# A change to a kernel

A Trainium2 kernel in Tile for eight cores. Each change is traced through the code before it is run; then its result is given, and at the end why.

## The inputs

From the reference program:

~~~python
kernel_name = 'mk_xattn_ffn_d1_seqx_r4_16de3d'
~~~

The reference program's inputs, by name, type and shape, before any split over the cores:

~~~text
x: bfloat16 [4, 512, 512]
ctx_2048: bfloat16 [4, 1024, 512]
mask_1xSxS2_ff0: bfloat16 [1, 512, 1024]
L0_xattn_Wq: bfloat16 [512, 2048]
L0_xattn_bq: bfloat16 [2048]
L0_xattn_Wk: bfloat16 [512, 512]
L0_xattn_bk: bfloat16 [512]
L0_xattn_Wv: bfloat16 [512, 512]
L0_xattn_bv: bfloat16 [512]
L0_xattn_Wo: bfloat16 [2048, 512]
L0_xattn_qn_w: bfloat16 [128]
L0_xattn_kn_w: bfloat16 [128]
L0_ffn_w_gate: bfloat16 [2048, 512]
L0_ffn_w_up: bfloat16 [2048, 512]
L0_ffn_w_down: bfloat16 [512, 2048]
~~~

## The kernel

This version passes the check below.

~~~python
import math
from contextlib import ExitStack
import concourse.bass as bass
import concourse.tile as tile
from concourse import mybir
from concourse.libnrt import (
    PhysicalAddress,
    get_dma_mask_from_physical,
    logical_to_physical_core_id,
)
from concourse.masks import make_identity
F32 = mybir.dt.float32
BF16 = mybir.dt.bfloat16
I32 = mybir.dt.int32
I16 = mybir.dt.int16
ALU = mybir.AluOpType
ACT = mybir.ActivationFunctionType
AX = mybir.AxisListType
ENG = mybir.EngineType
GROUPS = [list(range(8))]
MAGIC = 12582912.0
BMAGIC = 192.0
FFN_ELEMS = 2048 * 512
W_LIMIT = 4.0
M_LIMIT = 20.0
VW = 130
VOFF = 2048
KVW = VOFF + 16 * VW
PARTS = [(0, 256), (256, 384), (384, 512)]
def input_shard_spec():
    ab = ("core_a", "core_b")
    all8 = ("core_a", "core_b", "hbm")
    return {
        "x": (ab, "hbm", None),
        "ctx_2048": (ab, "hbm", None),
        "mask_1xSxS2_ff0": (None, "hbm", None),
        "L0_ffn_w_gate": (all8, None),
        "L0_ffn_w_up": (all8, None),
        "L0_ffn_w_down": (None, all8),
    }
def kernel(tc: tile.TileContext, ins: dict, outs: list) -> None:
    nc = tc.nc
    x, ctx, mask = ins["x"], ins["ctx_2048"], ins["mask_1xSxS2_ff0"]
    Wq, Wk, Wv, Wo = (ins["L0_xattn_" + n] for n in ("Wq", "Wk", "Wv", "Wo"))
    bq, bk, bv = (ins["L0_xattn_" + n] for n in ("bq", "bk", "bv"))
    qn, kn = ins["L0_xattn_qn_w"], ins["L0_xattn_kn_w"]
    wg, wu, wd = (ins["L0_ffn_" + n] for n in ("w_gate", "w_up", "w_down"))
    out = outs[0]
    with ExitStack() as es:
        cp = es.enter_context(tc.tile_pool(name="const", bufs=1))
        wp = es.enter_context(tc.tile_pool(name="work", bufs=2))
        ps = es.enter_context(tc.tile_pool(name="ps", bufs=1, space=bass.MemoryType.PSUM))
        def ps_s():
            return ps.tile([128, 2, 512], F32, name="s", tag="s", bufs=2)
        def ps_o(shape=(128, 512), dt=F32):
            return ps.tile(list(shape), dt, name="o", tag="o", bufs=3)
        def ps_t(shape=(128, 8, 128), dt=BF16):
            return ps.tile(list(shape), dt, name="t", tag="t", bufs=1)
        def w2k(name):
            return wp.tile([128, 4, 256], BF16, name=name, tag="pe", bufs=4)
        def pm2k(name):
            return wp.tile([128, 4, 256], BF16, name=name, tag="pm", bufs=3)
        def f4k(shape, name):
            return wp.tile(list(shape), F32, name=name, tag="f4", bufs=4)
        def t1k(shape, name):
            return wp.tile(list(shape), BF16, name=name, tag="t1", bufs=4)
        es.enter_context(tc.manual_schedule(engines={ENG.PE, ENG.Activation, ENG.DVE}))
        wk_s = cp.tile([128, 4, 512], BF16, name="wk_s")
        wv_s = cp.tile([128, 4, 512], BF16, name="wv_s")
        x_n = cp.tile([128, 2, 512], BF16, name="x_n")
        wq_s = cp.tile([128, 4, 2048], BF16, name="wq_s", tag="b16")
        m_n = cp.tile([128, 2, 2, 512], BF16, name="m_n", tag="m4")
        w_n = [cp.tile([128, 1024], BF16, name=f"w_n{i}") for i in range(3)]
        vec_n = cp.tile([26, 128], BF16, name="vec_n")
        def row(v):
            return v[:].rearrange("(h d) -> h d", d=128)
        ctxT = cp.tile([128, 4, 512], BF16, name="ctxT", tag="cT")
        em = cp.tile([128, 8, 256], BF16, name="em", tag="c4")
        nc.scalar.dma_start(out=vec_n[16:20, :], in_=row(bk))
        nc.scalar.dma_start(out=vec_n[24:25, :], in_=row(qn))
        nc.scalar.dma_start(out=vec_n[25:26, :], in_=row(kn))
        nc.gpsimd.dma_start(out=vec_n[0:16, :], in_=row(bq))
        nc.gpsimd.dma_start(out=vec_n[20:24, :], in_=row(bv))
        nc.scalar.preload_act_table_set("natural_log_exp_and_others")
        for c in range(4):
            nc.sync.dma_start(out=wk_s[:, c, :], in_=Wk[c * 128:(c + 1) * 128, :])
            nc.sync.dma_start_transpose(out=ctxT[:, c, :], in_=ctx[0, :, c * 128:(c + 1) * 128])
        nc.sync.dma_start(out=wv_s[:], in_=Wv[:, :].rearrange("(c p) n -> p c n", p=128))
        nc.sync.dma_start(out=x_n[:], in_=x[0, :, :].rearrange("(t p) n -> p t n", p=128))
        wq_v = Wq[:, :].rearrange("(c p) n -> p c n", p=128)
        def load_wq(g):
            nc.sync.dma_start(out=wq_s[:, :, g * 512:(g + 1) * 512], in_=wq_v[:, :, g * 512:(g + 1) * 512])
        load_wq(0)
        nc.sync.dma_start_transpose(out=w_n[0][:].rearrange("p (c f) -> p c f", c=4), in_=wg[:, :])
        nc.sync.dma_start_transpose(out=w_n[1][:].rearrange("p (c f) -> p c f", c=4), in_=wu[:, :])
        nc.sync.dma_start_transpose(out=w_n[2][:].rearrange("p (j d) -> p j d", j=2), in_=wd[:, :])
        load_wq(1)
        half = nc.sync.partition_id() % 2
        for b, lo in enumerate((half * 512, (1 - half) * 512)):
            nc.sync.dma_start_transpose(out=em[:, b * 4:(b + 1) * 4, :], in_=mask[0, :, bass.ds(lo, 512)])
        for g in range(2, 4):
            load_wq(g)
        m_v = mask[0, :, :].rearrange("(t p) e -> p t e", p=128)
        nc.sync.dma_start(out=m_n[:, :, 0, :], in_=m_v[:, :, bass.ds(half * 512, 512)])
        nc.sync.dma_start(out=m_n[:, :, 1, :], in_=m_v[:, :, bass.ds((1 - half) * 512, 512)])
        ident = cp.tile([128, 128], BF16, name="ident")
        make_identity(nc, ident[:])
        onesm = cp.tile([128, 128], BF16, name="onesm")
        nc.vector.memset(onesm[:], 1.0 / 128.0)
        onesf = cp.tile([128, 128], F32, name="onesf")
        nc.vector.memset(onesf[:], 1.0)
        neghalf = cp.tile([128, 1], F32, name="neghalf")
        nc.vector.memset(neghalf[:], -0.5)
        eps6 = cp.tile([128, 1], F32, name="eps6")
        nc.vector.memset(eps6[:], 1e-6)
        eps5 = cp.tile([128, 1], F32, name="eps5")
        nc.vector.memset(eps5[:], 1e-5)
        magic = cp.tile([128, 1], F32, name="magic")
        nc.vector.memset(magic[:], MAGIC)
        lnsc = cp.tile([128, 1], F32, name="lnsc")
        nc.vector.memset(lnsc[:], -0.5 * math.log(128.0))
        kv = [cp.tile([128, KVW], BF16, name=f"kv{i}") for i in range(2)]
        def kT(j):
            return kv[j][:, 0:2048].rearrange("p (g e) -> p g e", g=4)
        def vv(j):
            return kv[j][:, VOFF:KVW].rearrange("p (t g c) -> p t g c", t=4, g=4)
        nc.gpsimd.memset(vv(0)[:, :, :, 128:130], 1.0)
        warm = ps_t((128, 128), F32)
        def warm_up(n):
            for _ in range(n):
                nc.tensor.matmul(warm[:], lhsT=onesm[:], rhs=onesm[:], start=True, stop=True)
        warm_up(21)
        st = cp.tile([128, 2, 6], F32, name="st")
        mv = cp.tile([128, 2, 2], F32, name="mv")
        rs = cp.tile([128, 2], F32, name="rs")
        xl = cp.tile([128, 2, 512], BF16, name="xl")
        wqk = cp.tile([128, 1], F32, name="wqk")
        vec = cp.tile([128, 26], F32, name="vec")
        def x_stats(t):
            nc.vector.bn_stats(out=st[:, t, :], in_=x_n[:, t, :])
            nc.vector.bn_aggr(out=mv[:, t, :], in_=st[:, t, :])
        def x_rstd():
            nc.scalar.activation(out=rs[:], in_=mv[:, :, 1], func=ACT.Ln, bias=eps5[:], scale=1.0)
            nc.scalar.activation(out=rs[:], in_=rs[:], func=ACT.Exp, scale=-0.5)
        ksq = cp.tile([128, 4, 512], BF16, name="ksq", tag="b6")
        xT = cp.tile([128, 4, 256], BF16, name="xT")
        kps = {}
        def k_proj(c):
            for g in (2, 3, 0, 1):
                if c == 0:
                    kps[g] = ps_s()[:, 0, :] if g < 2 else ps_o()[:]
                nc.tensor.matmul(kps[g], lhsT=wk_s[:, c, g * 128:(g + 1) * 128], rhs=ctxT[:, c, :], start=(c == 0), stop=(c == 3))
        def k_store(g):
            s = kps.pop(g)
            nc.scalar.activation(out=ksq[:, g, :], in_=s, func=ACT.Square, bias=vec[:, 16 + g:17 + g], scale=1.0)
            nc.vector.tensor_scalar(out=kT(0)[:, g, :], in0=s, scalar1=vec[:, 16 + g:17 + g], scalar2=wqk[:], op0=ALU.add, op1=ALU.mult)
        krs = {}
        def k_ssq(gp):
            ss = ps_t((128, 8), F32)
            for j in range(8):
                g, t = gp * 2 + j // 4, j % 4
                nc.tensor.matmul(ss[:, j:j + 1], lhsT=ksq[:, g, t * 128:(t + 1) * 128], rhs=onesm[:, 0:1], start=True, stop=True)
            kl = wp.tile([128, 8], F32, name="kl", tag="nl", bufs=3)
            nc.scalar.activation(out=kl[:], in_=ss[:], func=ACT.Ln, bias=eps6[:], scale=1.0)
            kr = wp.tile([128, 8], BF16, name="kr", tag="nr", bufs=3)
            nc.scalar.activation(out=kr[:], in_=kl[:], func=ACT.Exp, bias=lnsc[:], scale=-0.5)
            krs[gp] = kr
        def k_mul(gp):
            kr = krs.pop(gp)
            bc = ps_s()
            for j in range(8):
                nc.tensor.matmul(bc[:, j // 4, (j % 4) * 128:(j % 4 + 1) * 128], lhsT=kr[:, j:j + 1].broadcast_to([128, 128]), rhs=ident[:], start=True, stop=True)
            kk = kv[0][:, gp * 1024:(gp + 1) * 1024]
            nc.vector.tensor_mul(out=kk, in0=bc[:].rearrange("p a b -> p (a b)"), in1=kk)
        def v_proj(t):
            s = ps_o()
            for c in range(4):
                nc.tensor.matmul(s[:], lhsT=ctxT[:, c, t * 128:(t + 1) * 128], rhs=wv_s[:, c, :], start=(c == 0), stop=(c == 3))
            sv = s[:].rearrange("p (g d) -> p g d", g=4)
            nc.scalar.copy(out=vv(0)[:, t, :, 0:128], in_=sv)
        def xl_norm(t):
            nc.vector.tensor_scalar(out=xl[:, t, :], in0=x_n[:, t, :], scalar1=mv[:, t, 0:1], scalar2=rs[:, t:t + 1], op0=ALU.subtract, op1=ALU.mult)
        def xl_transpose():
            tp = ps_o((128, 4, 256), BF16)
            for t in range(2):
                for c in range(4):
                    nc.tensor.transpose(tp[:, c, t * 128:(t + 1) * 128], xl[:, t, c * 128:(c + 1) * 128], ident[:])
            nc.vector.tensor_copy(out=xT[:], in_=tp[:])
        wst = cp.tile([128, 3], F32, name="wst")
        def w_sum(i):
            if i == 0:
                wabs = w2k("wabs")
                nc.scalar.activation(out=wabs[:].rearrange("p a b -> p (a b)"), in_=w_n[i][:], func=ACT.Abs, accum_out=wst[:, i:i + 1])
            else:
                nc.vector.tensor_reduce(out=wst[:, i:i + 1], in_=w_n[i][:], axis=AX.X, op=ALU.add, apply_absolute_value=True)
        def exp_mask(b):
            emb = em[:, :, b * 128:(b + 1) * 128]
            nc.scalar.activation(out=emb, in_=emb, func=ACT.Exp)
        for c in range(4):
            k_proj(c)
            if c == 2:
                vt = ps_t((128, 26))
                nc.tensor.transpose(vt[:], vec_n[:], ident[0:26, 0:26])
                nc.vector.tensor_copy(out=vec[:], in_=vt[:])
                nc.vector.tensor_mul(out=wqk[:], in0=vec[:, 24:25], in1=vec[:, 25:26])
        for g in (2, 3, 0, 1):
            k_store(g)
        x_stats(0)
        x_stats(1)
        v_proj(0)
        k_ssq(1)
        v_proj(1)
        k_ssq(0)
        x_rstd()
        k_mul(1)
        v_proj(2)
        v_proj(3)
        xl_norm(0)
        xl_norm(1)
        xl_transpose()
        k_mul(0)
        exp_mask(0)
        w_sum(0)
        w_sum(1)
        w_sum(2)
        QT = cp.tile([128, 16, 256], BF16, name="QT", tag="b8a")
        qbs, sqs, qrs, late = {}, {}, {}, []
        def q_half(g, jp):
            if jp == 0:
                if g == 2:
                    late.append(cp.tile([128, 2, 4, 256], BF16, name="qb23", tag="cT"))
                qbs[g] = late[0][:, g - 2, :, :] if g >= 2 else pm2k("qb")[:]
            qb = qbs[g]
            q = ps_o((128, 2, 256))
            for j in range(2):
                h = g * 4 + jp * 2 + j
                for c in range(4):
                    nc.tensor.matmul(q[:, j, :], lhsT=wq_s[:, c, h * 128:(h + 1) * 128], rhs=xT[:, c, :], start=(c == 0), stop=(c == 3))
            for j in range(2):
                h = g * 4 + jp * 2 + j
                if g == 3 and jp == 0:
                    nc.vector.tensor_scalar_add(out=qb[:, jp * 2 + j, :], in0=q[:, j, :], scalar1=vec[:, h:h + 1])
                else:
                    nc.scalar.activation(out=qb[:, jp * 2 + j, :], in_=q[:, j, :], func=ACT.Identity, bias=vec[:, h:h + 1], scale=1.0)
        def q_square(g):
            sq = w2k("sq")
            eng = nc.gpsimd if g >= 2 else nc.vector
            eng.tensor_mul(out=sq[:], in0=qbs[g], in1=qbs[g])
            sqs[g] = sq
        def q_proj(g):
            q_half(g, 0)
            q_half(g, 1)
            q_square(g)
        def q_ssq(g):
            sq = sqs.pop(g)
            ss = ps_t((128, 8), F32)
            for j in range(8):
                nc.tensor.matmul(ss[:, j:j + 1], lhsT=sq[:, j // 2, (j % 2) * 128:(j % 2 + 1) * 128], rhs=onesm[:, 0:1], start=True, stop=True)
            ql = wp.tile([128, 8], F32, name="ql", tag="nl", bufs=3)
            nc.scalar.activation(out=ql[:], in_=ss[:], func=ACT.Ln, bias=eps6[:], scale=1.0)
            qr = wp.tile([128, 8], BF16, name="qr", tag="nr", bufs=3)
            nc.scalar.activation(out=qr[:], in_=ql[:], func=ACT.Exp, scale=-0.5)
            qrs[g] = qr
        def q_mul(g):
            qr = qrs.pop(g)
            bc = ps_s()
            for j in range(8):
                nc.tensor.matmul(bc[:, j // 4, (j % 4) * 128:(j % 4 + 1) * 128], lhsT=qr[:, j:j + 1].broadcast_to([128, 128]), rhs=ident[:], start=True, stop=True)
            nc.vector.tensor_mul(out=QT[:, g * 4:(g + 1) * 4, :], in0=bc[:].rearrange("p a (b c) -> p (a b) c", b=2), in1=qbs.pop(g))
        def q_mul_half(g, j2):
            qr = qrs[g]
            bc = ps_t((128, 512), F32)
            for j in range(4):
                nc.tensor.matmul(bc[:, j * 128:(j + 1) * 128], lhsT=qr[:, j2 * 4 + j:j2 * 4 + j + 1].broadcast_to([128, 128]), rhs=ident[:], start=True, stop=True)
            nc.vector.tensor_mul(out=QT[:, g * 4 + j2 * 2:g * 4 + j2 * 2 + 2, :], in0=bc[:].rearrange("p (b c) -> p b c", b=2), in1=qbs[g][:, j2 * 2:j2 * 2 + 2, :])
        q_proj(0)
        exp_mask(1)
        with tc.collective(replica_groups=GROUPS, shared_outs=[kv[1][:]], sems=1, alternate_barrier_sems=True) as cc:
            for arm in tc.SwitchCoreId([ENG.Pool], n=128):
                me = arm.pa.phys
                other = me ^ 1
                pa = PhysicalAddress.from_phys(other)
                cc.remote_dma(kv[1][:], kv[0][:], remote_sem=cc.sems[0], pid=pa.pnc, routing_id=pa.rid, dma_engine_mask=get_dma_mask_from_physical(me, other))
            cc.wait_inc(cc.sems[0], 16, acquire=[kv[1][:]])
        wall = cp.tile([128, 8, 3], F32, name="wall")
        with tc.collective(replica_groups=GROUPS, shared_outs=[wall[:]], sems=1) as cc:
            inc = cc.remote_dma_broadcast_einops(wall[:], wst[:], remote_sem=cc.sems[0], repeat="R p f -> S p R f")
            cc.wait_inc(cc.sems[0], inc, acquire=[wall[:]])
        mx = cp.tile([128, 2, 512], BF16, name="mx", tag="s2")
        rmx = cp.tile([128, 3], F32, name="rmx")
        bad = cp.tile([128, 3], BF16, name="bad")
        cnt = cp.tile([128, 1], F32, name="cnt")
        flag = cp.tile([128, 1], I32, name="flag")
        def bound_check():
            yield
            for t in range(2):
                nc.vector.tensor_scalar(out=mx[:].rearrange("p t e -> p (t e)"), in0=m_n[:, t, :, :].rearrange("p b e -> p (b e)"), scalar1=1.0, scalar2=-3.0e38, op0=ALU.mult, op1=ALU.max, accum_out=rmx[:, t:t + 1])
                yield
            nc.vector.tensor_copy(out=rmx[:, 2:3], in_=wqk[:])
            yield
            nc.vector.tensor_mul(out=rmx[:], in0=rmx[:], in1=rmx[:])
            yield
            nc.vector.tensor_scalar(out=bad[:, 0:2], in0=rmx[:, 0:2], scalar1=M_LIMIT * M_LIMIT, scalar2=None, op0=ALU.is_gt)
            yield
            nc.vector.tensor_scalar(out=bad[:, 2:3], in0=rmx[:, 2:3], scalar1=W_LIMIT * W_LIMIT, scalar2=None, op0=ALU.is_gt)
            yield
            bt = ps_o((128, 3), F32)
            nc.tensor.matmul(bt[:], lhsT=onesm[:], rhs=bad[:], start=True, stop=True)
            yield
            nc.vector.tensor_reduce(out=cnt[:], in_=bt[:], axis=AX.X, op=ALU.max)
            yield
            nc.vector.tensor_scalar(out=flag[:], in0=cnt[:], scalar1=0.0, scalar2=None, op0=ALU.is_gt)
        chk = bound_check()
        def step(it):
            next(it, None)
        step(chk)
        q_proj(1)
        q_ssq(0)
        q_half(2, 0)
        q_mul(0)
        q_half(2, 1)
        q_square(2)
        q_ssq(1)
        wsum = cp.tile([128, 3], F32, name="wsum")
        wmean = cp.tile([128, 3], F32, name="wmean")
        wscale = cp.tile([128, 3], F32, name="wscale")
        wsend = cp.tile([128, 2048], BF16, name="wsend", tag="b6")
        wsend_d = cp.tile([128, 1024], BF16, name="wsend_d")
        wb = [cp.tile([128, 1024], BF16, name=f"wb{i}") for i in range(3)]
        def w_total():
            nc.vector.tensor_reduce(out=wsum[:], in_=wall[:].rearrange("p r f -> p f r"), axis=AX.X, op=ALU.add)
        def w_means():
            wtp = ps_t((128, 3), F32)
            nc.tensor.matmul(wtp[:], lhsT=onesf[:], rhs=wsum[:], start=True, stop=True)
            nc.vector.tensor_scalar(out=wmean[:], in0=wtp[:], scalar1=1.0 / FFN_ELEMS, scalar2=1e-5, op0=ALU.mult, op1=ALU.max)
            nc.vector.reciprocal(out=wscale[:], in_=wmean[:])
        def w_round(i):
            nc.gpsimd.tensor_scalar(out=wb[i][:], in0=w_n[i][:], scalar1=wscale[:, i:i + 1], scalar2=BMAGIC, op0=ALU.mult, op1=ALU.add)
        def w_clip(i):
            nc.vector.tensor_scalar(out=wb[i][:], in0=wb[i][:], scalar1=BMAGIC + 1.0, scalar2=BMAGIC - 1.0, op0=ALU.min, op1=ALU.max)
        def w_store(i):
            dst = wsend[:, i * 1024:(i + 1) * 1024] if i < 2 else wsend_d[:]
            nc.vector.tensor_scalar_sub(out=dst, in0=wb[i][:], scalar1=BMAGIC)
        OT = cp.tile([128, 32, 128], BF16, name="OT", tag="b8b")
        xqT = cp.tile([128, 2, 4, 128], BF16, name="xqT")
        x1s = [cp.tile([128, 512], F32, name=f"x1_{t}") for t in range(2)]
        agus = [cp.tile([128, 2], F32, name=f"agu_{t}") for t in range(2)]
        def scal(name):
            return wp.tile([128, 1], F32, name=name, tag=name, bufs=2)
        xos = {}
        def wo_part(t, lo, hi, first=0, last=16):
            if lo == first:
                xos[t] = ps_t((128, 512), F32)[:] if t == 0 else ps_s()[:, 0, :] if last == 8 else ps_o()[:]
            for h in range(lo, hi):
                nc.tensor.matmul(xos[t], lhsT=OT[:, h * 2 + t, :], rhs=wo_s[:, h, :], start=(h == first), stop=(h == last - 1), skip_group_check=True)
        xqs = {}
        def ln2(t, off, base):
            x1, agu = x1s[t], agus[t]
            nc.vector.tensor_add(out=x1[:], in0=xos.pop(t), in1=base)
            yield
            st2 = wp.tile([128, 6], F32, name="st2")
            mv2 = wp.tile([128, 2], F32, name="mv2")
            nc.vector.bn_stats(out=st2[:], in_=x1[:])
            yield
            nc.vector.bn_aggr(out=mv2[:], in_=st2[:])
            yield
            d = f4k((128, 512), "d")
            if off:
                nc.gpsimd.tensor_scalar(out=d[:], in0=x1[:], scalar1=mv2[:, 0:1], scalar2=None, op0=ALU.subtract)
            else:
                nc.vector.tensor_scalar_sub(out=d[:], in0=x1[:], scalar1=mv2[:, 0:1])
            v2, zr = scal("v2"), scal("zr")
            nc.vector.tensor_scalar(out=v2[:], in0=mv2[:, 1:2], scalar1=1.0 + 1e-6, scalar2=1e-11, op0=ALU.mult, op1=ALU.add)
            nc.gpsimd.tensor_tensor(out=zr[:], in0=v2[:], in1=neghalf[:], op=ALU.pow)
            yield
            am, qs = scal("am"), scal("qs")
            nc.vector.tensor_reduce(out=am[:], in_=d[:], axis=AX.X, op=ALU.max, apply_absolute_value=True)
            yield
            nc.vector.tensor_scalar(out=am[:], in0=am[:], scalar1=1e-5 * math.sqrt(1e-11), scalar2=1.0 / 127.0, op0=ALU.max, op1=ALU.mult)
            yield
            nc.vector.reciprocal(out=qs[:], in_=am[:])
            yield
            dq = f4k((128, 512), "dq")
            nc.vector.tensor_scalar(out=dq[:], in0=d[:], scalar1=qs[:], scalar2=MAGIC, op0=ALU.mult, op1=ALU.add)
            az = scal("az")
            nc.vector.tensor_mul(out=az[:], in0=am[:], in1=zr[:])
            yield
            xqs[t] = dq
            nc.vector.tensor_scalar_mul(out=agu[:], in0=wmean[:, 0:2], scalar1=az[:])
        xtp = {}
        def low_half(word):
            return word[:].bitcast(BF16).rearrange("p (f two) -> p f two", two=2)[:, :, 0]
        def xq_transpose(t):
            xq = low_half(xqs.pop(t))
            tp = ps_t((128, 4, 128))
            for c in range(4):
                nc.tensor.transpose(tp[:, c, :], xq[:, c * 128:(c + 1) * 128], ident[:])
            xtp[t] = tp
        def xq_store(t):
            tp = xtp.pop(t)
            nc.vector.tensor_scalar(out=xqT[:, t, :, :], in0=tp[:].bitcast(I16), scalar1=127.0, scalar2=-128.0, op0=ALU.min, op1=ALU.max)
        W = cp.tile([128, 8, 2048], BF16, name="W")
        WD = cp.tile([128, 8, 1024], BF16, name="WD")
        def w_gather(dst, src):
            with tc.collective(replica_groups=GROUPS, shared_outs=[dst[:]], sems=1) as cc:
                inc = cc.remote_dma_broadcast_einops(dst[:], src[:], remote_sem=cc.sems[0], repeat="R p f -> S p R f")
                cc.wait_inc(cc.sems[0], inc, acquire=[dst[:]])
        blocks = [(t, g, b) for t in range(2) for g in range(4) for b in range(4)]
        NB = len(blocks)
        sts, pes, pms, accs = {}, {}, {}, {}
        def scores(k):
            t, g, b = blocks[k]
            s = ps_s()
            for i in range(2):
                e = b * 2 + i
                nc.tensor.matmul(s[:, i, :], lhsT=kT(e // 4)[:, g, (e % 4) * 128:(e % 4 + 1) * 128], rhs=QT[:, g * 4:g * 4 + 4, t * 128:(t + 1) * 128], start=True, stop=True)
            pe = w2k("pe")
            nc.scalar.activation(out=pe[:].rearrange("p a b -> p (a b)"), in_=s[:].rearrange("p a b -> p (a b)"), func=ACT.Exp)
            pes[k] = pe
        def masked(k):
            t, g, b = blocks[k]
            pm = pm2k("pm")
            nc.vector.tensor_mul(
                out=pm[:].rearrange("p a b -> p (a b)").rearrange("p (i h q) -> p i h q", i=2, h=4),
                in0=pes.pop(k)[:].rearrange("p a b -> p (a b)").rearrange("p (i h q) -> p i h q", i=2, h=4),
                in1=em[:, 2 * b:2 * b + 2, t * 128:(t + 1) * 128].unsqueeze(2).broadcast_to([128, 2, 4, 128]))
            pms[k] = pm
        def values(k):
            t, g, b = blocks[k]
            if b == 0:
                accs[t, g] = [ps_o((128, 2, VW)) for _ in range(2)]
            pm = pms.pop(k)[:].rearrange("p a b -> p (a b)").rearrange("p (i h q) -> p i h q", i=2, h=4)
            for h in range(4):
                for i in range(2):
                    e = b * 2 + i
                    nc.tensor.matmul(accs[t, g][h // 2][:, h % 2, 0:129], lhsT=pm[:, i, h, :], rhs=vv(e // 4)[:, e % 4, g, 0:129], start=(b == 0 and h % 2 == 0 and i == 0), stop=(b == 3 and i == 1), skip_group_check=True)
        ons, otp = {}, {}
        def normalise(t, g, hp):
            if hp == 0:
                ons[t, g] = t1k((128, 4, 128), "on")
            o, on = accs[t, g][hp], ons[t, g]
            rc = wp.tile([128, 2, 1], F32, name="rc", bufs=4)
            nc.vector.reciprocal(out=rc[:], in_=o[:, :, 128:129])
            nc.vector.tensor_mul(out=on[:, 2 * hp:2 * hp + 2, :], in0=o[:, :, 0:128], in1=rc[:].broadcast_to([128, 2, 128]))
        def o_transpose(t, g, tp=None):
            on = ons.pop((t, g))
            tp = ps_t((128, 4, 128)) if tp is None else tp
            for h in range(4):
                nc.tensor.transpose(tp[:, h, :], on[:, h, :], ident[:])
            otp[t, g] = tp
        def o_store(t, g):
            tp = otp.pop((t, g))
            if (t, g) in ((0, 3), (1, 0), (1, 1), (1, 2)):
                nc.scalar.activation(out=OT[:, g * 8 + t:g * 8 + 8:2, :], in_=tp[:], func=ACT.Identity, bias=vec[:, 20 + g:21 + g], scale=1.0)
            else:
                nc.vector.tensor_scalar_add(out=OT[:, g * 8 + t:g * 8 + 8:2, :], in0=tp[:], scalar1=vec[:, 20 + g:21 + g])
        fillers = {}
        def at(k, fn):
            fillers.setdefault(k, []).append(fn)
        early, first = {}, {}
        def pre(k, fn):
            early.setdefault(k, []).append(fn)
        def lead(k, fn):
            first.setdefault(k, []).append(fn)
        at(0, lambda: q_mul_half(1, 1))
        at(1, lambda: q_ssq(2))
        at(2, lambda: q_mul_half(2, 0))
        at(3, lambda: q_ssq(3))
        at(4, lambda: q_mul_half(2, 1))
        at(5, lambda: q_mul_half(3, 0))
        at(6, lambda: q_mul_half(3, 1))
        pre(5, lambda: w_total())
        at(7, lambda: w_means())
        for i in range(3):
            at(7, lambda i=i: w_round(i))
        for i, k in enumerate((10, 12, 14)):
            pre((9, 10, 13)[i], lambda i=i: w_clip(i))
            pre(k, lambda i=i: w_store(i))
        at(13, lambda: w_gather(W, wsend))
        at(15, lambda: w_gather(WD, wsend_d))
        for k, t, g in ((9, 0, 0), (13, 0, 1), (16, 0, 2), (18, 0, 3), (25, 1, 0), (26, 1, 1), (29, 1, 2)):
            at(k, lambda k=k, t=t, g=g: o_transpose(t, g, ps_o((128, 4, 128), BF16) if k in (9, 13, 25) else None))
            (pre if k == 16 else lead)(k + 1, lambda t=t, g=g: o_store(t, g))
        for q in range(4):
            at(19 + q, lambda q=q: wo_part(0, q * 4, q * 4 + 4))
        for k in (20, 21, 21, 21, 22, 22):
            pre(k, lambda: step(chk))
        at(22, lambda: step(chk))
        for k in (23, 24):
            pre(k, lambda: step(chk))
        ln2_0 = ln2(0, True, x_n[:, 0, :])
        pre(23, lambda: step(ln2_0))
        for k in (26, 26, 26):
            pre(k, lambda: step(ln2_0))
        at(29, lambda: step(ln2_0))
        for k in (30, 30, 31, 31):
            pre(k, lambda: step(ln2_0))
        for q in range(2):
            at(30 + q, lambda q=q: wo_part(1, q * 4, q * 4 + 4, last=8))
        scores(0)
        q_half(3, 0)
        masked(0)
        q_half(3, 1)
        q_square(3)
        wo_s = cp.tile([128, 16, 512], BF16, name="wo_s", tag="b16")
        wo_v = Wo[:, :].rearrange("(h p) n -> p h n", p=128)
        for q in range(2):
            nc.sync.dma_start(out=wo_s[:, q * 8:(q + 1) * 8, :], in_=wo_v[:, q * 8:(q + 1) * 8, :])
        scores(1)
        q_mul_half(1, 0)
        for k in range(NB):
            for fn in first.get(k, []):
                fn()
            if k + 2 < NB:
                scores(k + 2)
            if k + 1 < NB:
                masked(k + 1)
            for fn in early.get(k, []):
                fn()
            if k % 4 == 0 and k > 0:
                normalise(*blocks[k - 1][:2], 1)
            ahead = k in (12, 16, 24, 30, 31)
            for fn in fillers.get(k, []) if ahead else []:
                fn()
            values(k)
            if k % 4 == 3:
                normalise(*blocks[k][:2], 0)
            for fn in [] if ahead else fillers.get(k, []):
                fn()
        def exact_attention(t):
            for h in range(16):
                g = h // 4
                s = ps_s()
                for j in range(2):
                    nc.tensor.matmul(s[:, j, :], lhsT=QT[:, h, t * 128:(t + 1) * 128], rhs=kT(j)[:, g, :], start=True, stop=True)
                sm = f4k((128, 2, 512), "sm")
                nc.vector.tensor_add(out=sm[:], in0=s[:], in1=m_n[:, t, :, :])
                nmx, den, rden = scal("nmx"), scal("den"), scal("rden")
                nc.vector.tensor_reduce(out=nmx[:], in_=sm[:].rearrange("p a b -> p (a b)"), axis=AX.X, op=ALU.max)
                nc.vector.tensor_scalar_mul(out=nmx[:], in0=nmx[:], scalar1=-1.0)
                p = w2k("p")
                nc.scalar.activation(out=p[:].rearrange("p a b -> p (a b)"), in_=sm[:].rearrange("p a b -> p (a b)"), func=ACT.Exp, bias=nmx[:], scale=1.0, accum_out=den[:])
                tp = ps_t()
                pf = p[:].rearrange("p a b -> p (a b)")
                for e in range(8):
                    nc.tensor.transpose(tp[:, e, :], pf[:, e * 128:(e + 1) * 128], ident[:])
                pT = pm2k("pT")
                nc.vector.tensor_copy(out=pT[:].rearrange("p a b -> p (a b)"), in_=tp[:].rearrange("p a b -> p (a b)"))
                o = ps_o((128, 128))
                pTf = pT[:].rearrange("p a b -> p (a b)")
                for e in range(8):
                    nc.tensor.matmul(o[:], lhsT=pTf[:, e * 128:(e + 1) * 128], rhs=vv(e // 4)[:, e % 4, g, 0:128], start=(e == 0), stop=(e == 7))
                nc.vector.reciprocal(out=rden[:], in_=den[:])
                on = t1k((128, 128), "onx")
                nc.vector.tensor_scalar_mul(out=on[:], in0=o[:], scalar1=rden[:])
                ot = ps_t((128, 128))
                nc.tensor.transpose(ot[:], on[:], ident[:])
                nc.vector.tensor_scalar_add(out=OT[:, h * 2 + t, :], in0=ot[:], scalar1=vec[:, 20 + g:21 + g])
        recv = cp.tile([128, 2, 8, 512], BF16, name="recv")
        nc.gpsimd.memset(recv[:].rearrange("p a b c -> p (a b c)").bitcast(F32), 0.0)
        cc = es.enter_context(tc.collective(replica_groups=GROUPS, shared_outs=[recv[:]], sems=2 + len(PARTS), alternate_barrier_sems=True))
        out_v = out[:, :, :].flatten_outer_dims().rearrange("(r t p) d -> p r t d", p=128, t=2)
        sends = []
        def send_all():
            for arm in tc.SwitchCoreId([ENG.Pool, ENG.SP], n=256):
                rank = arm.logical % 8
                base = arm.logical - rank
                tgt = logical_to_physical_core_id(base % 128, arm.node_id_4, trn_type="TRN2")
                pa = PhysicalAddress.from_phys(tgt)
                mask = get_dma_mask_from_physical(arm.pa.phys, tgt)
                if not rank:
                    cc.wait_entry_barrier(synchronizes=[])
                for sem, (t, lo, hi, yo, store) in zip(cc.sems, sends):
                    if rank:
                        cc.remote_dma(recv[:, t, rank, lo:hi], yo, remote_sem=sem, pid=pa.pnc, routing_id=pa.rid, dma_engine_mask=mask)
                    else:
                        nc.gpsimd.tensor_copy(out=recv[:, t, 0, lo:hi], in_=yo)
                        cc.wait_inc(sem, 80, acquire=[recv[:, t, :, lo:hi]])
                        if store is not None:
                            nc.sync.dma_start(out=out_v[:, :, t, store:hi], in_=recv[:, t, :, store:hi])
            sends.clear()
        hbs = [
            QT[:].rearrange("p h q -> p (h q)").bitcast(F32).rearrange("p (n f) -> p n f", n=4),
            OT[:].rearrange("p h q -> p (h q)").bitcast(F32).rearrange("p (n f) -> p n f", n=4),
        ]
        hsts = [cp.tile([128, 2, 4], F32, name=f"hst_{t}") for t in range(2)]
        hqs = [scal(f"hqs{t}") for t in range(2)]
        hdqs = [scal(f"hdq{t}") for t in range(2)]
        hTs, hTt = {}, {}
        gus, sgs, hss_ = {}, {}, {}
        def gate_up(t, n, apart=False, mid=None):
            if apart:
                sg_ps, up = ps_o()[:], ps_s()[:, 1, :]
            else:
                s = ps_s()
                sg_ps, up = s[:, 0, :], s[:, 1, :]
            for gu in range(2):
                if gu and mid:
                    mid()
                for c in range(4):
                    nc.tensor.matmul(up if gu else sg_ps, lhsT=xqT[:, t, c, :], rhs=W[:, 2 * n:2 * n + 2, gu * 1024 + c * 256: gu * 1024 + (c + 1) * 256], start=(c == 0), stop=(c == 3))
            sg = f4k((128, 512), "sg")
            nc.scalar.activation(out=sg[:], in_=sg_ps, func=ACT.Silu, scale=agus[t][:, 0:1])
            gus[t, n], sgs[t, n] = up, sg
        def h_mul(t, n):
            hb = hbs[t][:, n, :]
            nc.vector.scalar_tensor_tensor(out=hb, in0=gus.pop((t, n)), scalar=agus[t][:, 1:2], in1=sgs.pop((t, n))[:], op0=ALU.mult, op1=ALU.mult)
        def h_max(t, n):
            nc.vector.tensor_reduce(out=hsts[t][:, 1, n:n + 1], in_=hbs[t][:, n, :], axis=AX.X, op=ALU.max, apply_absolute_value=True)
        def h_sq(t, n):
            hs = t1k((128, 512), "hs")
            nc.scalar.activation(out=hs[:], in_=hbs[t][:, n, :], func=ACT.Square, accum_out=hsts[t][:, 0, n:n + 1])
        hMs = [scal(f"hM{t}") for t in range(2)]
        def h_scale(t, dequant=False, meanwhile=None):
            hM = hMs[t]
            hss, hv, hr = scal("hss"), scal("hv"), scal("hr")
            nc.vector.tensor_reduce(out=hM[:], in_=hsts[t][:, 1, :], axis=AX.X, op=ALU.max)
            if dequant:
                nc.vector.tensor_reduce(out=hss[:], in_=hsts[t][:, 0, :], axis=AX.X, op=ALU.add)
            nc.vector.tensor_scalar(out=hM[:], in0=hM[:], scalar1=1e-8, scalar2=1.0 / 127.0, op0=ALU.max, op1=ALU.mult)
            if meanwhile:
                meanwhile()
            if dequant:
                nc.vector.tensor_scalar(out=hv[:], in0=hss[:], scalar1=1.0 / 2048.0, scalar2=1e-6, op0=ALU.mult, op1=ALU.add)
            nc.vector.reciprocal(out=hqs[t][:], in_=hM[:])
            def rest():
                if not dequant:
                    nc.vector.tensor_reduce(out=hss[:], in_=hsts[t][:, 0, :], axis=AX.X, op=ALU.add)
                    nc.vector.tensor_scalar(out=hv[:], in0=hss[:], scalar1=1.0 / 2048.0, scalar2=1e-6, op0=ALU.mult, op1=ALU.add)
                nc.gpsimd.tensor_tensor(out=hr[:], in0=hv[:], in1=neghalf[:], op=ALU.pow)
                nc.vector.tensor_mul(out=hdqs[t][:], in0=hMs[t][:], in1=wmean[:, 2:3])
                return lambda: nc.vector.tensor_mul(out=hdqs[t][:], in0=hdqs[t][:], in1=hr[:])
            return rest
        has = {}
        def h_magic(t, n, act):
            ha = f4k((128, 512), "ha")
            if act:
                nc.scalar.activation(out=ha[:], in_=hbs[t][:, n, :], func=ACT.Identity, scale=hqs[t][:], bias=magic[:])
            else:
                nc.vector.tensor_scalar(out=ha[:], in0=hbs[t][:, n, :], scalar1=hqs[t][:], scalar2=MAGIC, op0=ALU.mult, op1=ALU.add)
            has[t, n] = ha
        tps = {}
        def h_transpose(t, n):
            hq = low_half(has.pop((t, n)))
            tp = ps_o((128, 4, 128), BF16)
            for c in range(4):
                nc.tensor.transpose(tp[:, c, :], hq[:, c * 128:(c + 1) * 128], ident[:])
            tps[t, n] = tp
        def h_clip(t, n):
            hTs[t, n] = hTt[t][:, n, :, :]
            nc.vector.tensor_scalar(out=hTs[t, n], in0=tps.pop((t, n))[:].bitcast(I16), scalar1=127.0, scalar2=-128.0, op0=ALU.min, op1=ALU.max)
        def down(t, n, y, lo, hi, start, stop):
            for c in range(4):
                kk = n * 4 + c
                R, jj = kk // 2, kk % 2
                nc.tensor.matmul(y, lhsT=hTs[t, n][:, c, :], rhs=WD[:, R, jj * 512 + lo: jj * 512 + hi], start=(start and c == 0), stop=(stop and c == 3), skip_group_check=True)
        hTt[0] = cp.tile([128, 4, 4, 128], BF16, name="hT0", tag="c4")[:]
        hTt[1] = m_n[:].rearrange("p t b e -> p (t b e)").rearrange("p (n c q) -> p n c q", n=4, c=4)
        yo0 = cp.tile([128, 512], BF16, name="yo0")
        yo1 = cp.tile([128, 512], BF16, name="yo1")
        def result(t, yo, y, lo, hi, store):
            nc.vector.scalar_tensor_tensor(out=yo[:, lo:hi], in0=y, scalar=hdqs[t][:], in1=x1s[t][:, lo:hi], op0=ALU.mult, op1=ALU.add)
            sends.append((t, lo, hi, yo[:, lo:hi], store))
        def finish(ln2_1, wo_rest=None):
            nc.scalar.preload_act_table_set("silu_and_others")
            cc.rebase()
            gate_up(0, 0)
            if wo_rest:
                wo_rest()
            h_mul(0, 0)
            gate_up(0, 1)
            for _ in range(4):
                step(ln2_1)
            gate_up(0, 2)
            h_sq(0, 0)
            h_mul(0, 1)
            for _ in range(4):
                step(ln2_1)
            h_mul(0, 2)
            step(ln2_1)
            gate_up(0, 3, mid=lambda: xq_transpose(1))
            xq_store(1)
            h_sq(0, 1)
            h_max(0, 0)
            h_max(0, 1)
            gate_up(1, 0)
            h_sq(0, 2)
            h_max(0, 2)
            h_mul(0, 3)
            h_max(0, 3)
            rest0 = h_scale(0)
            h_sq(0, 3)
            h_mul(1, 0)
            gate_up(1, 1)
            h_magic(0, 0, True)
            h_magic(0, 1, False)
            h_max(1, 0)
            h_mul(1, 1)
            gate_up(1, 2)
            h_transpose(0, 1)
            h_transpose(0, 0)
            h_magic(0, 2, True)
            h_magic(0, 3, False)
            fin0 = rest0()
            h_clip(0, 1)
            h_mul(1, 2)
            h_clip(0, 0)
            h_max(1, 1)
            h_max(1, 2)
            gate_up(1, 3, True)
            h_transpose(0, 3)
            h_transpose(0, 2)
            h_sq(1, 0)
            h_sq(1, 1)
            h_mul(1, 3)
            h_sq(1, 2)
            h_clip(0, 3)
            h_max(1, 3)
            h_clip(0, 2)
            h_sq(1, 3)
            fin1 = h_scale(1, True)()
            y0s = [ps_t((128, 512), F32)[:, 0:256], ps_s()[:, 0, 0:256]]
            half = [(0, 256), (256, 512)]
            def down0(p, n, start=False, stop=False):
                lo, hi = half[p]
                down(0, n, y0s[p], lo, hi, start, stop)
            for n in (0, 1):
                for p in range(2):
                    down0(p, n, start=n == 0)
            down0(0, 3)
            down0(0, 2, stop=True)
            down0(1, 3)
            h_magic(1, 0, False)
            h_magic(1, 1, True)
            fin0()
            h_transpose(1, 0)
            result(0, yo0, y0s[0], 0, 256, 0)
            h_clip(1, 0)
            down0(1, 2, stop=True)
            h_magic(1, 2, False)
            h_magic(1, 3, True)
            h_transpose(1, 1)
            h_clip(1, 1)
            ys = [ps_s()[:, 0, :], ps_t((128, 512), F32)[:], ps_o()[:]]
            parts = [(ys[p][:, 0:hi - lo], lo, hi) for p, (lo, hi) in enumerate(PARTS)]
            def down1(p, n):
                y, lo, hi = parts[p]
                down(1, n, y, lo, hi, n == 0, n == 3)
            for p in range(3):
                down1(p, 0)
            result(0, yo0, y0s[1], 256, 512, 256)
            h_transpose(1, 2)
            h_clip(1, 2)
            h_transpose(1, 3)
            h_clip(1, 3)
            fin1()
            for p, store in enumerate((0, None, 256)):
                for n in range(1, 4):
                    down1(p, n)
                result(1, yo1, *parts[p], store)
            send_all()
        xq_transpose(0)
        xq_store(0)
        normalise(1, 3, 1)
        nc.vector.tensor_add(out=x1s[1][:], in0=xos.pop(1), in1=x_n[:, 1, :])
        unsafe = nc.values_load(flag[0:1, 0:1], engines=[ENG.PE, ENG.Activation, ENG.DVE, ENG.Pool, ENG.SP], min_val=0, max_val=1)
        with tc.If(unsafe == 0, preferred_fallthrough_block=True) as fast:
            wo_part(1, 8, 12, first=8)
            o_transpose(1, 3)
            o_store(1, 3)
            finish(ln2(1, False, x1s[1][:]), lambda: wo_part(1, 12, 16, first=8))
        with fast.Else():
            for t in range(2):
                exact_attention(t)
            wo_part(0, 0, 16)
            for _ in ln2(0, False, x_n[:, 0, :]):
                pass
            xq_transpose(0)
            xq_store(0)
            wo_part(1, 0, 16)
            finish(ln2(1, False, x_n[:, 1, :]))
~~~

## The check

Each version is built for the chip and then run in the instruction-level simulator with its race detector on. The run must end, and the outputs must be finite and agree with the reference within bounds. A version can fail by a data race, a semaphore race, a deadlock, NaN or inf, wrong values, a read of memory that it has not written, or a refusal by the build. The simulator fills memory that was never written with NaN and refuses most reads of bytes that still belong to an earlier tile. Tile gives a tile its slot at its first write; tiles of one tag take their slots in the order in which the code first writes them, while other ready work may be reordered; a deadlock over slots is found when the kernel is built.

## Change 1, to the kernel above

~~~diff
--- before.py
+++ after.py
@@ -76,28 +76,30 @@
             return v[:].rearrange("(h d) -> h d", d=128)
         ctxT = cp.tile([128, 4, 512], BF16, name="ctxT", tag="cT")
         em = cp.tile([128, 8, 256], BF16, name="em", tag="c4")
+        wk_v = Wk[:, :].rearrange("(c p) n -> p c n", p=128)
+        for c in (0, 2):
+            nc.scalar.dma_start(out=wk_s[:, c:c + 2, :], in_=wk_v[:, c:c + 2, :])
         nc.scalar.dma_start(out=vec_n[16:20, :], in_=row(bk))
         nc.scalar.dma_start(out=vec_n[24:25, :], in_=row(qn))
         nc.scalar.dma_start(out=vec_n[25:26, :], in_=row(kn))
         nc.gpsimd.dma_start(out=vec_n[0:16, :], in_=row(bq))
         nc.gpsimd.dma_start(out=vec_n[20:24, :], in_=row(bv))
         nc.scalar.preload_act_table_set("natural_log_exp_and_others")
-        for c in range(4):
-            nc.sync.dma_start(out=wk_s[:, c, :], in_=Wk[c * 128:(c + 1) * 128, :])
-            nc.sync.dma_start_transpose(out=ctxT[:, c, :], in_=ctx[0, :, c * 128:(c + 1) * 128])
+        for c in (0, 2):
+            nc.sync.dma_start_transpose(out=ctxT[:, c:c + 2, :], in_=ctx[0, :, c * 128:(c + 2) * 128])
         nc.sync.dma_start(out=wv_s[:], in_=Wv[:, :].rearrange("(c p) n -> p c n", p=128))
         nc.sync.dma_start(out=x_n[:], in_=x[0, :, :].rearrange("(t p) n -> p t n", p=128))
         wq_v = Wq[:, :].rearrange("(c p) n -> p c n", p=128)
         def load_wq(g):
             nc.sync.dma_start(out=wq_s[:, :, g * 512:(g + 1) * 512], in_=wq_v[:, :, g * 512:(g + 1) * 512])
         load_wq(0)
+        half = nc.sync.partition_id() % 2
+        for b, lo in enumerate((half * 512, (1 - half) * 512)):
+            nc.sync.dma_start_transpose(out=em[:, b * 4:(b + 1) * 4, :], in_=mask[0, :, bass.ds(lo, 512)])
+        load_wq(1)
         nc.sync.dma_start_transpose(out=w_n[0][:].rearrange("p (c f) -> p c f", c=4), in_=wg[:, :])
         nc.sync.dma_start_transpose(out=w_n[1][:].rearrange("p (c f) -> p c f", c=4), in_=wu[:, :])
         nc.sync.dma_start_transpose(out=w_n[2][:].rearrange("p (j d) -> p j d", j=2), in_=wd[:, :])
-        load_wq(1)
-        half = nc.sync.partition_id() % 2
-        for b, lo in enumerate((half * 512, (1 - half) * 512)):
-            nc.sync.dma_start_transpose(out=em[:, b * 4:(b + 1) * 4, :], in_=mask[0, :, bass.ds(lo, 512)])
         for g in range(2, 4):
             load_wq(g)
         m_v = mask[0, :, :].rearrange("(t p) e -> p t e", p=128)
@@ -129,7 +131,7 @@
         def warm_up(n):
             for _ in range(n):
                 nc.tensor.matmul(warm[:], lhsT=onesm[:], rhs=onesm[:], start=True, stop=True)
-        warm_up(21)
+        warm_up(25)
         st = cp.tile([128, 2, 6], F32, name="st")
         mv = cp.tile([128, 2, 2], F32, name="mv")
         rs = cp.tile([128, 2], F32, name="rs")
@@ -188,11 +190,7 @@
             nc.vector.tensor_copy(out=xT[:], in_=tp[:])
         wst = cp.tile([128, 3], F32, name="wst")
         def w_sum(i):
-            if i == 0:
-                wabs = w2k("wabs")
-                nc.scalar.activation(out=wabs[:].rearrange("p a b -> p (a b)"), in_=w_n[i][:], func=ACT.Abs, accum_out=wst[:, i:i + 1])
-            else:
-                nc.vector.tensor_reduce(out=wst[:, i:i + 1], in_=w_n[i][:], axis=AX.X, op=ALU.add, apply_absolute_value=True)
+            nc.vector.tensor_reduce(out=wst[:, i:i + 1], in_=w_n[i][:], axis=AX.X, op=ALU.add, apply_absolute_value=True)
         def exp_mask(b):
             emb = em[:, :, b * 128:(b + 1) * 128]
             nc.scalar.activation(out=emb, in_=emb, func=ACT.Exp)
@@ -220,9 +218,9 @@
         xl_transpose()
         k_mul(0)
         exp_mask(0)
+        exp_mask(1)
         w_sum(0)
         w_sum(1)
-        w_sum(2)
         QT = cp.tile([128, 16, 256], BF16, name="QT", tag="b8a")
         qbs, sqs, qrs, late = {}, {}, {}, []
         def q_half(g, jp):
@@ -238,7 +236,7 @@
                     nc.tensor.matmul(q[:, j, :], lhsT=wq_s[:, c, h * 128:(h + 1) * 128], rhs=xT[:, c, :], start=(c == 0), stop=(c == 3))
             for j in range(2):
                 h = g * 4 + jp * 2 + j
-                if g == 3 and jp == 0:
+                if (g, jp) in ((1, 1), (3, 0)):
                     nc.vector.tensor_scalar_add(out=qb[:, jp * 2 + j, :], in0=q[:, j, :], scalar1=vec[:, h:h + 1])
                 else:
                     nc.scalar.activation(out=qb[:, jp * 2 + j, :], in_=q[:, j, :], func=ACT.Identity, bias=vec[:, h:h + 1], scale=1.0)
@@ -274,7 +272,6 @@
                 nc.tensor.matmul(bc[:, j * 128:(j + 1) * 128], lhsT=qr[:, j2 * 4 + j:j2 * 4 + j + 1].broadcast_to([128, 128]), rhs=ident[:], start=True, stop=True)
             nc.vector.tensor_mul(out=QT[:, g * 4 + j2 * 2:g * 4 + j2 * 2 + 2, :], in0=bc[:].rearrange("p (b c) -> p b c", b=2), in1=qbs[g][:, j2 * 2:j2 * 2 + 2, :])
         q_proj(0)
-        exp_mask(1)
         with tc.collective(replica_groups=GROUPS, shared_outs=[kv[1][:]], sems=1, alternate_barrier_sems=True) as cc:
             for arm in tc.SwitchCoreId([ENG.Pool], n=128):
                 me = arm.pa.phys
@@ -315,6 +312,7 @@
             next(it, None)
         step(chk)
         q_proj(1)
+        w_sum(2)
         q_ssq(0)
         q_half(2, 0)
         q_mul(0)
@@ -462,6 +460,8 @@
             early.setdefault(k, []).append(fn)
         def lead(k, fn):
             first.setdefault(k, []).append(fn)
+        recv = cp.tile([128, 2, 8, 512], BF16, name="recv")
+        at(18, lambda: nc.vector.memset(recv[:, 0, 0, 0:1], 0.0))
         at(0, lambda: q_mul_half(1, 1))
         at(1, lambda: q_ssq(2))
         at(2, lambda: q_mul_half(2, 0))
@@ -556,7 +556,6 @@
                 ot = ps_t((128, 128))
                 nc.tensor.transpose(ot[:], on[:], ident[:])
                 nc.vector.tensor_scalar_add(out=OT[:, h * 2 + t, :], in0=ot[:], scalar1=vec[:, 20 + g:21 + g])
-        recv = cp.tile([128, 2, 8, 512], BF16, name="recv")
         nc.gpsimd.memset(recv[:].rearrange("p a b c -> p (a b c)").bitcast(F32), 0.0)
         cc = es.enter_context(tc.collective(replica_groups=GROUPS, shared_outs=[recv[:]], sems=2 + len(PARTS), alternate_barrier_sems=True))
         out_v = out[:, :, :].flatten_outer_dims().rearrange("(r t p) d -> p r t d", p=128, t=2)
~~~

### Trace

1. The hunks in order.
 - Hunk 1a: `wk_s` is filled by two loads on the Activation queue, chunks 0-1 and 2-3, instead of four on SP. `ctxT` is filled by two transposes of 256 columns instead of four of 128.
 - Hunk 1b: the two mask transposes into `em` and `load_wq(1)` move ahead of the three `w_n` transposes.
 - Hunk 2: `warm_up(21)` becomes `warm_up(25)`; PSUM tag `t`.
 - Hunk 3: `w_sum(0)` becomes a VectorE reduce; its `wabs` tile of tag `pe` disappears.
 - Hunk 4: `exp_mask(1)` moves before `w_sum(0)`; `w_sum(2)` leaves this place.
 - Hunk 5: the bias add of q half (1,1) moves from ScalarE to VectorE.
 - Hunk 6: the old `exp_mask(1)` after `q_proj(0)` goes.
 - Hunk 7: `w_sum(2)` appears after `q_proj(1)`.
 - Hunks 8 and 9: `recv` is created before the block loop, with a one-column VectorE memset at filler 18; the old creation goes.

2. Do the wider `wk_s` loads put the same bytes in place? `wk_v` is `"(c p) n -> p c n"`, so `wk_s[p, c, n] = Wk[c*128+p, n]`. For c=0 the slice 0:2 takes rows 0-255; for c=2, rows 256-511. The old line wrote `Wk[c * 128:(c + 1) * 128, :]` to chunk c, the same rows. Both sides have shape [128, 2, 512], partitions in dim 0, no cast. Contents agree.

3. Does a 256-column transpose place its blocks as `k_proj` expects? The output is `ctxT[:, c:c + 2, :]`, [128, 2, 512], from a [512, 256] source. `k_proj(c)` uses `ctxT[:, c, :]` as columns c*128 to c*128+127 of the context. The `em` transpose has the same form: [128, 4, 256] from [256, 512], with `em[:, 2 * b:2 * b + 2, ...]` read as consecutive 128-key blocks. So block index is the slower part of the column: c=0 gives columns 0-127 and 128-255, c=2 gives 256-383 and 384-511. All four chunks are covered, the dtype is 2-byte, and the destination is SBUF. The Trainium skill's page on DMA says that transposes of two streams in flight together corrupt each other; here every transpose still starts from `nc.sync`, and the new Activation loads are plain copies. One stream remains.

4. Do the moved mask transposes lose an operand? `half` is defined directly above their loop and the `m_n` loads that use it come later. `wq_s` groups are still loaded 0, 1, 2, 3. Reader `exp_mask(0)` is traced after both `em` transposes. Nothing is lost.

5. Warm-up: 25 matmuls on the same tile, each `start=True, stop=True`. The count feeds no constant. The next tile of tag `t` is `vt` either way.

6. `w_sum(0)`: `w_n[0]` is [128, 1024] bf16 in SBUF, `wst[:, 0:1]` fp32. The reduce is the form already written for i=1. Dropping `wabs` removes one user of tag `pe`; its remaining tiles are taken in code order over four slots, with one fewer to release.

7. `exp_mask(1)` earlier: it works on `em[:, :, 128:256]`, disjoint from `exp_mask(0)`'s 0:128, after both transposes. First reader is `masked(k)`, far later. In order.

8. q half (1,1): `qb[:, 2 + j, :]` is written by `tensor_scalar_add` from `q[:, j, :]` in PSUM with `vec[:, h:h + 1]`, h = 6 and 7. There is one PSUM tensor input, and the output is SBUF bf16. The two halves of `qb` are disjoint, and `q_square(1)` follows on VectorE. This is legal.

9. Who reads `wst`, and when, now that `w_sum(2)` has moved? The code order after the change is:
 - `w_sum(0)`, `w_sum(1)`, writing columns 0 and 1;
 - `q_proj(0)`;
 - the `kv[1]` collective;
 - the `wall` collective, with `cc.remote_dma_broadcast_einops(wall[:], wst[:], ...)`;
 - `bound_check` set up, `step(chk)`;
 - `q_proj(1)`;
 - `w_sum(2)`, writing `wst[:, 2:3]`.

 The broadcast names the whole of `wst[:]`, [128, 3]. Is there any other writer of column 2 before it? `wst = cp.tile([128, 3], F32, name="wst")` is followed by no memset. The only writes are in `w_sum(i)`, and i=2 now comes after the broadcast.

10. Could scheduling put `w_sum(2)` first all the same? Dependencies follow from the order in which accesses are traced. A read traced before a write to the same bytes gives the write a wait on the read. So the reduce into column 2 is held behind the broadcast, never the reverse. No schedule supplies column 2 in time. The broadcast sends 4 bytes per partition that nothing has written, on every core.

11. Is the column used? `w_total` sums `wall` over the eight ranks into `wsum`; `w_means` makes `wmean[:, 2:3]` and `wscale[:, 2:3]`. `w_round(2)` scales `w_n[2]` by the latter, and `rest` multiplies `wmean[:, 2:3]` into `hdqs`. So the down projection would get a wrong scale from the fill, were the read let through. The matmul with `onesf` keeps columns apart, so columns 0 and 1 stay sound.

12. `recv`: it has its own tag in a pool with one buffer, 16 KiB per partition as before. The memset at 18 writes [128, 1] bf16 in element 0. The later `nc.gpsimd.memset` covers all of `recv`, including those bytes, and is ordered behind it as write after write. The creation before the loop precedes the filler's lambda. The collective is entered after both. No fault here.

13. Weighing. All other hunks keep their bytes and order. The moved `w_sum(2)` leaves `wst[:, 2:3]` unwritten when the broadcast reads it, certain on every schedule and early in the run. It should be met first as a read of never-written memory; NaN found downstream in `wall` or `wsum` is the second way that it might be reported.

Verdict before the run: it reads memory that it has not written, or goes out of bounds (chance of passing: 3 in 100).

### Result

The version read memory that it had not written, or went out of bounds.

~~~text
concourse.bass_interp.WorkerFailure: Worker process crashed during simulation: 1 (exit code 1), 4 (exit code 1), 5 (exit code 1), 6 (exit code 1), 7 (exit code 1)
Worker 1 raised RuntimeError: Attempt to read data for sbuf tensor wst_197 (id: 35) accessed memory that's partially uninitialized
(The other workers' errors are in this exception's `raised`, and on stderr.)
~~~

## Trying a fix

Steps 9 and 10 found it: worker 1's partially uninitialized `wst_197` is `wst`, whose column 2 `w_sum(2)` writes only after the `wall` broadcast reads all three. That reduce must precede the broadcast; after `q_proj(0)` it still stays later than its old place.

~~~diff
--- before.py
+++ after.py
@@ -273,4 +273,5 @@
             nc.vector.tensor_mul(out=QT[:, g * 4 + j2 * 2:g * 4 + j2 * 2 + 2, :], in0=bc[:].rearrange("p (b c) -> p b c", b=2), in1=qbs[g][:, j2 * 2:j2 * 2 + 2, :])
         q_proj(0)
+        w_sum(2)
         with tc.collective(replica_groups=GROUPS, shared_outs=[kv[1][:]], sems=1, alternate_barrier_sems=True) as cc:
             for arm in tc.SwitchCoreId([ENG.Pool], n=128):
@@ -313,5 +314,4 @@
         step(chk)
         q_proj(1)
-        w_sum(2)
         q_ssq(0)
         q_half(2, 0)
~~~

All three columns of `wst` are now written before the broadcast is traced, so its read waits for each reduce. The patch adds no tile, semaphore or slot use, and nothing in `q_proj(0)` depends on `w_sum(2)`. What remains is a fault that the early stop hid, in the wide context transposes or in `recv`, whose one-column VectorE memset is followed by the full Pool memset before the collective. Both look ordered and correct. Chance of passing: 88 in 100.

The patched version passed the check.

The run confirms that with `w_sum(2)` ahead of the broadcast the check passes, and that neither the wide context transposes nor `recv` hid a second fault it reports; the patched version was not run on a chip. The patch cures the fault. It gives up part of the change: the third reduce now stands before `q_proj(1)` on VectorE. Moving the `wall` collective behind the later reduce would also put the write first.

## Why change 1 failed

The deciding rule is that, outside loops and critical sections, bytes must be written in code order before a read of them, this collective's send of `wst` included: Tile makes a write traced after a read wait for that read, so there such a write does not supply the bytes read. The message and the stated check show that the unwritten read is refused; the order follows from how Tile tracks accesses. In the passing kernel all three sums stood before the send, which protected it.

A chip would be harmed too (not run): stale bytes in column 2 would reach every core's `wmean[:, 2:3]` and so `wscale` and `hdqs`, giving wrong weights in the down projection.

The trace in hindsight. The forecast before the run was right, by the true cause. Step 9 decided it by listing the calls in code order and finding no other writer of column 2; step 10 closed the escape through rescheduling. The result settles step 13's doubt whether the read or a later NaN is reported first: the read of `wst` is. Recounted: the 16 KiB of step 12 is 2 * 8 * 512 * 2 bytes, and h = 6 and 7 in step 8 is 1 * 4 + 1 * 2 + j. Step 3's block order in the wider transpose rests on the form of the `em` transpose; the patched version leaves that line alone and passes. The trace named no second fault.

To carry over. When a change moves one of several calls that each fill a part of a tile, find every reader of that part, reads and collective sends of the whole tile included, and check that the moved call still stands before it in the code.
